# A change to a kernel

A Trainium2 kernel in Tile for eight cores. Each change is traced through the code before it is run; then its result is given, and at the end why.

## The inputs

From the reference program:

~~~python
kernel_name = 'mk_adj_ffn_d1_adj_r2_0c1cb7'
~~~

The reference program's inputs, by name, type and shape, before any split over the cores:

~~~text
x: bfloat16 [8192, 128]
adj: bfloat16 [8192, 8192]
L0_gnn_W: bfloat16 [128, 128]
L0_ffn_W_fx: bfloat16 [512, 128]
L0_ffn_b_fx: bfloat16 [512]
L0_ffn_W_x: bfloat16 [512, 128]
L0_ffn_b_x: bfloat16 [512]
L0_ffn_W_slice: bfloat16 [64, 64]
L0_ffn_b_slice: bfloat16 [64]
L0_ffn_temperature: bfloat16 [1, 8, 1, 1]
L0_ffn_hy_in_w: bfloat16 [1168, 512]
L0_ffn_hy_conv_w: bfloat16 [640, 3]
L0_ffn_hy_conv_b: bfloat16 [640]
L0_ffn_hy_dt_bias: bfloat16 [8]
L0_ffn_hy_A_log: bfloat16 [8]
L0_ffn_hy_D: bfloat16 [8]
L0_ffn_hy_fcD_w: bfloat16 [8, 512]
L0_ffn_hy_norm_w: bfloat16 [512]
L0_ffn_hy_out_w: bfloat16 [512, 512]
L0_ffn_out_w: bfloat16 [128, 512]
L0_ffn_out_b: bfloat16 [128]
~~~

## The kernel

This version passes the check below.

~~~python
import numpy as np
import concourse.bass as bass
import concourse.tile as tile
from concourse import mybir
B = mybir.dt.bfloat16
F = mybir.dt.float32
U = mybir.dt.uint32
ACT = mybir.ActivationFunctionType
ALU = mybir.AluOpType
AX = mybir.AxisListType
GROUPS = [list(range(8))]
def input_shard_spec():
    rows = ("core_a", "core_b", "hbm")
    return {"x": (rows, None), "adj": (rows, None)}
def _consts():
    p = np.arange(128)
    ident = np.eye(128)
    e4 = (p[:, None] % 32 == np.arange(32)[None, :])
    half = p // 64
    r = p % 64
    same = half[:, None] == half[None, :]
    fw = half == 0
    lm = same & np.where(fw[:, None], r[:, None] > r[None, :], r[:, None] < r[None, :])
    t = np.arange(64)
    rm = np.where(fw[:, None], r[:, None] <= t[None, :] - 1, r[:, None] >= t[None, :] + 1)
    id2 = r[:, None] == t[None, :]
    sel = np.zeros((128, 128))
    sel[0] = 1
    sel[32] = 1
    parts = [ident, e4, lm, rm, same, id2, sel]
    offs, o = [], 0
    for a in parts:
        offs.append((o, o + a.shape[1]))
        o += a.shape[1]
    return np.concatenate([a.astype(np.float32) for a in parts], axis=1), offs
def kernel(tc, ins, outs):
    nc = tc.nc
    w = {k[7:] if k.startswith("L0_ffn_") else k: v for k, v in ins.items()}
    x, adj, out = ins["x"], ins["adj"], outs[0]
    cnp, offs = _consts()
    NCON = cnp.shape[1]
    ctab = nc.inline_tensor(np.ascontiguousarray(cnp))
    KB = 1024
    with (
        tc.sbuf_pool(name="const", bufs=1) as cp,
        tc.sbuf_pool(name="keep", bufs=1) as kp,
        tc.sbuf_pool(name="big", bufs=1) as bigp,
        tc.sbuf_pool(name="stg", bufs=6) as stg,
        tc.psum_pool(name="psy", bufs=1) as psy,
        tc.psum_pool(name="psw", bufs=4) as psw,
        tc.psum_pool(name="psd", bufs=1) as psd,
    ):
        nc.scalar.preload_act_table_set("natural_log_exp_and_others")
        Sall = [kp.tile([128, 8, 128], B, name=f"Sall{t}") for t in range(8)]
        Urecv = kp.tile([128, 8, 264], B, name="Urecv")
        AT = [bigp.tile([128, 32, 128], U, name=f"AT{t}", offset=16 * KB * t) for t in range(8)]
        adjv = adj.rearrange("(q p t) (R s c) -> t q s p R c", q=4, p=32, t=8, R=8, s=4)
        tiles = {}
        def issue(g):
            if g >= 32:
                return
            t, q = g // 4, g % 4
            st = stg.tile([128, 2048], B, name="st")
            tiles[g] = st
            for s in range(4):
                eng = nc.gpsimd if s == 3 else nc.sync
                eng.dma_start(out=st[32 * s:32 * s + 32, :].rearrange("p (R c) -> p R c", R=8), in_=adjv[t, q, s])
        xo = kp.tile([128, 8, 128], B, name="xo")
        nc.scalar.dma_start(out=xo[:], in_=x.rearrange("(p t) d -> p t d", t=8))
        con = cp.tile([128, NCON], F, name="con")
        nc.scalar.dma_start(out=con[:], in_=ctab[:, :])
        for g in range(5):
            issue(g)
        conb = cp.tile([128, NCON], B, name="conb")
        def cf(i):
            return con[:, offs[i][0]:offs[i][1]]
        def cb(i):
            return conb[:, offs[i][0]:offs[i][1]]
        identb, e4f, lmf, rmf, rmb = cb(0), cf(1), cf(2), cf(3), cb(3)
        samef, id2f, selb = cf(4), cf(5), cb(6)
        onesb = cp.tile([128, 128], B, name="onesb")
        nc.vector.memset(onesb[:], 1.0)
        onesf = cp.tile([128, 1], F, name="onesf")
        nc.vector.memset(onesf[:], 1.0)
        o32 = cp.tile([128, 1], F, name="o32")
        nc.vector.memset(o32[:], 1.0 / 32)
        r512 = cp.tile([128, 1], B, name="r512")
        nc.vector.memset(r512[:], 1.0 / 512)
        epsb = cp.tile([128, 1], F, name="epsb")
        nc.vector.memset(epsb[:], 1e-5)
        cm = tc.collective(replica_groups=GROUPS, shared_outs=[s[:] for s in Sall] + [Urecv[:]], sems=9)
        cc = cm.__enter__()
        mv1 = kp.tile([128, 8, 2], F, name="mv1")
        for t in range(8):
            bs = cp.tile([128, 6], F, name="bs", bufs=2)
            nc.vector.bn_stats(bs[:], xo[:, t, :])
            nc.vector.bn_aggr(mv1[:, t, :], bs[:])
        nc.vector.tensor_copy(conb[:], con[:])
        negid = cp.tile([128, 128], B, name="negid")
        nc.vector.tensor_scalar(out=negid[:], in0=cf(0), scalar1=-1.0, scalar2=None, op0=ALU.mult)
        lr1 = kp.tile([128, 8], F, name="lr1")
        nc.scalar.activation(lr1[:], mv1[:, :, 1], ACT.Ln, bias=epsb[:])
        nc.vector.tensor_scalar(out=lr1[:], in0=lr1[:], scalar1=-0.5, scalar2=None, op0=ALU.mult)
        def load(name, shape, ap, eng=None):
            tl = cp.tile(shape, B, name=name)
            (eng or nc.gpsimd).dma_start(out=tl[:], in_=ap)
            return tl
        W = {}
        def row(ap, n):
            return ap.rearrange("(o c) -> o c", o=1)
        loads = [
            ("Wn", [128, 128], ins["L0_gnn_W"][:, :]),
            ("wx", [128, 4, 128], w["W_x"].rearrange("(k p) d -> p k d", p=128)),
            ("ws2", [64, 2, 64], w["W_slice"][:, :].unsqueeze(1).to_broadcast([64, 2, 64])),
            ("tmpb", [128, 8], w["temperature"].rearrange("a h b c -> (a b) (h c)").to_broadcast([128, 8])),
            ("bxc", [128, 4], w["b_x"].rearrange("(k p) -> p k", p=128)),
            ("bsl", [1, 2, 64], row(w["b_slice"], 64).unsqueeze(1).to_broadcast([1, 2, 64])),
            ("wfx", [128, 4, 128], w["W_fx"].rearrange("(k p) d -> p k d", p=128)),
            ("bfx", [128, 512], row(w["b_fx"], 512).to_broadcast([128, 512])),
            ("obr", [128, 128], row(w["out_b"], 128).to_broadcast([128, 128])),
            ("ow", [128, 512], w["out_w"][:, :]),
            ("fcn", [8, 512], w["hy_fcD_w"][:, :]),
            ("nwb", [128, 4], w["hy_norm_w"].rearrange("(k p) -> p k", p=128)),
            ("cwx", [128, 4, 3], w["hy_conv_w"][0:512, :].rearrange("(k p) t -> p k t", p=128)),
            ("cwy", [64, 2, 3], w["hy_conv_w"][512:640, :].rearrange("(k p) t -> p k t", p=64)),
            ("convb", [1, 640], row(w["hy_conv_b"], 640)),
            ("dtb", [1, 8], row(w["hy_dt_bias"], 8)),
            ("drow", [1, 8], row(w["hy_D"], 8)),
            ("alog", [128, 8], row(w["hy_A_log"], 8).to_broadcast([128, 8])),
        ]
        def emit_loads(n):
            for _ in range(n):
                if loads:
                    nm, shp, ap = loads.pop(0)
                    W[nm] = load(nm, shp, ap)
        WT = cp.tile([128, 128], B, name="WT")
        Wl = cp.tile([128, 8, 64], B, name="Wl")
        bcr = cp.tile([128, 512], B, name="bcr")
        WfxT = cp.tile([128, 4, 128], B, name="WfxT")
        owbd = cp.tile([128, 4, 2, 128], B, name="owbd")
        wsbd = cp.tile([128, 2, 64], B, name="wsbd")
        rtemp = cp.tile([128, 8], F, name="rtemp")
        fc8 = cp.tile([128, 4, 8], B, name="fc8")
        nwf = cp.tile([128, 4], F, name="nwf")
        cwf = cp.tile([128, 6, 3], F, name="cwf")
        drep = cp.tile([1, 8, 64], B, name="drep")
        Arow = cp.tile([128, 8], F, name="Arow")
        def prep_f():
            for k in range(6):
                pn = 128 if k < 4 else 64
                nc.gpsimd.tensor_tensor(out=dia[0:pn, k, :, 0:pn], in0=identb[0:pn, 0:pn].unsqueeze(1).to_broadcast([pn, 3, pn]),
                                        in1=cwf[0:pn, k, :].unsqueeze(2).to_broadcast([pn, 3, pn]), op=ALU.mult)
        def prep_a():
            pw = psw.tile([128, 1024], B, name="pw", tag="w")
            nc.tensor.transpose(pw[:, 0:128], W["Wn"][:], identb)
            nc.tensor.transpose(pw[:, 128:192], W["ws2"][:].rearrange("p a b -> p (a b)"), identb[0:64, 0:64])
            nc.scalar.copy(WT[:], pw[:, 0:128])
            nc.gpsimd.memset(wsbd[:], 0.0)
            for a in range(2):
                nc.scalar.copy(wsbd[64 * a:64 * a + 64, a, :], pw[64 * a:64 * a + 64, 128:192])
            nc.vector.tensor_scalar(out=rtemp[:], in0=W["tmpb"][:], scalar1=1e-6, scalar2=None, op0=ALU.max)
            nc.vector.reciprocal(rtemp[:], rtemp[:])
        def prep_b():
            wsf = wsbd[:].rearrange("p a g -> p (a g)")
            pwl = psw.tile([128, 512], F, name="pwl", tag="w")
            for j in range(4):
                nc.tensor.matmul(pwl[:, 128 * j:128 * j + 128], W["wx"][:, j, :], wsf, start=True, stop=True, skip_group_check=True)
            nc.vector.tensor_tensor(out=Wl[:], in0=pwl[:].rearrange("p (h g) -> p h g", h=8), in1=rtemp[:].unsqueeze(2).to_broadcast([128, 8, 64]), op=ALU.mult)
        def prep_c():
            wsf = wsbd[:].rearrange("p a g -> p (a g)")
            pbc = psw.tile([128, 512], F, name="pbc", tag="w")
            for j in range(4):
                nc.tensor.matmul(pbc[0:1, 128 * j:128 * j + 128], W["bxc"][:, j:j + 1], wsf, start=True, stop=False, skip_group_check=True)
                nc.tensor.matmul(pbc[0:1, 128 * j:128 * j + 128], onesb[0:1, 0:1], W["bsl"][:].rearrange("p a g -> p (a g)"), start=False, stop=True, skip_group_check=True)
            bcf = cp.tile([1, 8, 64], F, name="bcf")
            nc.vector.tensor_tensor(out=bcf[:], in0=pbc[0:1, :].rearrange("p (h g) -> p h g", h=8), in1=rtemp[0:1, :].unsqueeze(2).to_broadcast([1, 8, 64]), op=ALU.mult)
            nc.gpsimd.memset(bcr[:], 0.0)
            bcf2 = bcf[:].rearrange("p h g -> p (h g)")
            nc.gpsimd.tensor_copy(bcr[0:1, :], bcf2)
            nc.gpsimd.tensor_tensor(out=bcr[32:33, :], in0=bcf2, in1=bcr[0:1, :], op=ALU.subtract)
        def prep_d():
            pw = psw.tile([128, 1024], B, name="pw", tag="w")
            for k in range(4):
                nc.tensor.transpose(pw[:, 128 * k:128 * k + 128], W["wfx"][:, k, :], identb)
            nc.scalar.copy(WfxT[:].rearrange("p k d -> p (k d)"), pw[:, 0:512])
        def prep_e():
            pw = psw.tile([128, 1024], B, name="pw", tag="w")
            for k in range(4):
                nc.tensor.transpose(pw[:, 128 * k:128 * k + 128], W["ow"][:, 128 * k:128 * k + 128], identb)
            for k in range(4):
                nc.tensor.transpose(pw[:, 512 + 8 * k:520 + 8 * k], W["fcn"][:, 128 * k:128 * k + 128], identb[0:8, 0:8])
            nc.gpsimd.memset(owbd[:], 0.0)
            for a in range(2):
                nc.scalar.copy(owbd[64 * a:64 * a + 64, :, a, :], pw[64 * a:64 * a + 64, 0:512].rearrange("p (k d) -> p k d", k=4))
            nc.scalar.copy(fc8[:].rearrange("p k h -> p (k h)"), pw[:, 512:544])
            nc.gpsimd.tensor_copy(nwf[:], W["nwb"][:])
            nc.gpsimd.tensor_copy(cwf[:, 0:4, :], W["cwx"][:])
            nc.gpsimd.tensor_copy(cwf[0:64, 4:6, :], W["cwy"][:])
            nc.gpsimd.tensor_copy(drep[:], W["drow"][:].unsqueeze(2).to_broadcast([1, 8, 64]))
            nc.vector.tensor_scalar(out=Arow[:], in0=W["alog"][:], scalar1=80.0, scalar2=None, op0=ALU.min)
            nc.scalar.activation(Arow[:], Arow[:], ACT.Exp)
        yps = [psy.tile([128, 512], F, name=f"yps{h}") for h in range(2)]
        dis = kp.tile([128, 8], F, name="dis")
        ldg = kp.tile([128, 8], F, name="ldg")
        def mm(i, tj, R):
            nc.tensor.matmul(yps[i // 4][:, 128 * (i % 4):128 * (i % 4) + 128], Sall[tj][:, R, :],
                             AT[i][:].bitcast(B).rearrange("p k (i r) -> p k i r", r=2)[:, 4 * R + tj // 2, :, tj % 2],
                             start=False, stop=False, skip_group_check=True)
        pend = []
        fin = {}
        sent = {}
        LAG, CHUNK = 5, 26
        def emit_mm(n, slot):
            k = 0
            while k < len(pend) and n > 0:
                if pend[k][0] <= slot:
                    mm(*pend.pop(k)[1:])
                    n -= 1
                else:
                    k += 1
        def rowsum(t, q, st):
            if q < 3:
                j1 = kp.tile([128, 2048], B, name="j1")
                nc.scalar.activation(j1[:], st, ACT.Copy, accum_out=fin[t][:, q:q + 1])
            elif t < 7:
                j2 = kp.tile([128, 2048], B, name="j2")
                nc.vector.tensor_scalar(out=j2[:], in0=st, scalar1=1.0, scalar2=0.0, op0=ALU.mult, op1=ALU.add, accum_out=fin[t][:, 3:4])
            else:
                j1 = kp.tile([128, 2048], B, name="j1")
                j2 = kp.tile([128, 2048], B, name="j2")
                nc.scalar.activation(j1[:, 0:896], st[:, 0:896], ACT.Copy, accum_out=fin[t][:, 3:4])
                nc.vector.tensor_scalar(out=j2[:, 0:1152], in0=st[:, 896:2048], scalar1=1.0, scalar2=0.0, op0=ALU.mult, op1=ALU.add, accum_out=fin[t][:, 4:5])
        def finish(t, slot):
            degp = fin.pop(t)
            dps = psd.tile([128, 1], F, name="dps")
            for q in range(4):
                o_ = dps[32 * q:32 * q + 32, :]
                last = t == 7 and q == 3
                nc.tensor.matmul(o_, e4f, degp[:, q:q + 1], start=True, stop=not last)
                if last:
                    nc.tensor.matmul(o_, e4f, degp[:, 4:5], start=False, stop=True)
            nc.scalar.activation(ldg[:, t:t + 1], dps[:], ACT.Ln, bias=onesf[:])
            rsd = kp.tile([128, 1], F, name="rsd", bufs=2)
            nc.scalar.activation(rsd[:], ldg[:, t:t + 1], ACT.Exp, scale=-0.5, bias=lr1[:, t:t + 1])
            S = kp.tile([128, 128], B, name="S", bufs=2)
            nc.vector.tensor_scalar(out=S[:], in0=xo[:, t, :], scalar1=mv1[:, t, 0:1], scalar2=rsd[:], op0=ALU.subtract, op1=ALU.mult)
            inc = cc.remote_dma_broadcast_einops(Sall[t][:], S[:], remote_sem=cc.sems[t], repeat="R p f -> S p R f")
            cc.wait_inc(cc.sems[t], inc, acquire=[Sall[t][:]])
            sent[t] = slot
            if t < 7:
                own(t, S)
                for tj in range(t):
                    pend.extend((max(slot, sent[tj] + LAG), t, tj, R) for R in range(8))
                pend.extend((slot + LAG, i, t, R) for R in range(8) for i in range(t + 1))
            return S
        def own(t, S):
            nc.tensor.matmul(yps[t // 4][:, 128 * (t % 4):128 * (t % 4) + 128], S[:], identb,
                             start=(t % 4 == 0), stop=False, skip_group_check=True)
        preps = {(2, 3): [prep_a], (3, 3): [prep_b], (4, 3): [prep_c], (5, 3): [prep_d], (6, 3): [prep_e]}
        ET = mybir.EngineType
        with tc.manual_schedule(engines={ET.PE, ET.Activation, ET.DVE, ET.Pool, ET.SP}):
            for slot in range(32):
                t, q = slot // 4, slot % 4
                issue(slot + 5)
                st = tiles[slot][:]
                if t not in fin:
                    fin[t] = kp.tile([128, 5], F, name="degp", bufs=3)
                if q == 3:
                    rowsum(t, q, st)
                nc.vector.transpose(AT[t][:, :, 32 * q:32 * q + 32].rearrange("p (R b) i -> p R b i", b=4),
                                    st.bitcast(U).rearrange("p (R i b) -> p R b i", R=8, b=4))
                if q == 0 and t > 0:
                    finish(t - 1, slot)
                if q < 3:
                    rowsum(t, q, st)
                if slot < 31:
                    emit_mm(CHUNK, slot)
                for f in preps.get((t, q), []):
                    f()
                if slot > 0:
                    emit_loads(2 if slot < 9 else 1)
            emit_mm(12, 31)
            S7 = finish(7, 31)
            inst = []
            for k0, n in ((0, 4), (4, 4), (8, 1)):
                s_ = stg.tile([128, 4, 512], B, name="wst", tag="st")
                nc.gpsimd.dma_start(out=s_[:, 0:n, :], in_=w["hy_in_w"][128 * k0:128 * (k0 + n), :].rearrange("(k p) c -> p k c", p=128))
                inst.append(s_)
            nc.gpsimd.dma_start(out=s_[0:16, 1, :], in_=w["hy_in_w"][1152:1168, :])
            hyo = stg.tile([128, 4, 512], B, name="wst", tag="st")
            nc.gpsimd.dma_start(out=hyo[:], in_=w["hy_out_w"].rearrange("(k p) c -> p k c", p=128))
            for tj in range(7):
                pend.extend((31, 7, tj, R) for R in range(8))
            emit_mm(1000, 40)
            own(7, S7)
        nc.scalar.activation(dis[:], ldg[:], ACT.Exp, scale=-0.5)
        off = [0]
        def bt(shape, dt, name):
            sz = {B: 2, F: 4}[dt]
            n = sz
            for s_ in shape[1:]:
                n *= s_
            o_ = off[0]
            off[0] += (n + 31) // 32 * 32
            return bigp.tile(shape, dt, name=name, offset=o_)
        def ring(n, shape, dt, name):
            tl = [bt(shape, dt, f"{name}{i}") for i in range(n)]
            return lambda i: tl[i % n]
        yTr = ring(3, [128, 128], B, "yT")
        rlr = ring(3, [128, 128], F, "rl")
        x1 = [bt([128, 128], F, f"x1_{t}") for t in range(8)]
        xn2 = [bt([128, 128], B, f"xn2_{t}") for t in range(8)]
        xTr = ring(8, [128, 128], B, "xT")
        if off[0] > 16 * KB:
            raise AssertionError(off[0])
        off[0] = 16 * KB
        exr = ring(3, [128, 8, 64], B, "ex")
        sw = [bt([128, 512], B, f"sw{t}") for t in range(8)]
        off[0] = 32 * KB
        inwT = [bt([128, 4, 1024 if a == 0 else 144], B, f"inwT{a}") for a in range(2)]
        off[0] = 48 * KB
        swT = bt([128, 4, 8, 128], B, "swT")
        st_sb = bt([128, 512], B, "st_sb")
        Us = bt([128, 264], B, "Us")
        off[0] = 64 * KB
        Fm = bt([128, 4, 2, 512], B, "Fm")
        dia = bt([128, 6, 3, 128], B, "dia")
        off[0] = 80 * KB
        x1b = bt([128, 8, 128], F, "x1b")
        os_ = bt([128, 8, 128], B, "os_")
        stp = psd.tile([128, 512], F, name="stp", tag="stp")
        pu = psd.tile([128, 260], F, name="dps", tag="dps")
        mv2 = kp.tile([128, 8, 2], F, name="mv2")
        rs2 = kp.tile([128, 8], F, name="rs2")
        seq = [0, 4, 1, 5, 2, 6, 3, 7]
        def stage_a(n):
            t = seq[n]
            yT = yTr(n)
            nc.scalar.copy(yT[:], yps[t // 4][:, 128 * (t % 4):128 * (t % 4) + 128])
            po = psw.tile([128, 128], F, name="po", tag="w")
            nc.tensor.matmul(po[:], yT[:], WT[:], start=True, stop=True)
            rl = rlr(n)
            nc.scalar.activation(rl[:], po[:], ACT.Relu, scale=dis[:, t:t + 1])
            nc.gpsimd.tensor_tensor(out=x1[t][:], in0=rl[:], in1=xo[:, t, :], op=ALU.add)
        def stage_b(n):
            t = seq[n]
            bs = kp.tile([128, 6], F, name="bs2", bufs=3)
            nc.vector.bn_stats(bs[:], x1[t][:])
            nc.vector.bn_aggr(mv2[:, t, :], bs[:])
            nc.scalar.activation(rs2[:, t:t + 1], mv2[:, t, 1:2], ACT.Ln, bias=epsb[:])
            nc.scalar.activation(rs2[:, t:t + 1], rs2[:, t:t + 1], ACT.Exp, scale=-0.5)
            nc.vector.tensor_scalar(out=xn2[t][:], in0=x1[t][:], scalar1=mv2[:, t, 0:1], scalar2=rs2[:, t:t + 1], op0=ALU.subtract, op1=ALU.mult)
            pt = psw.tile([128, 128], B, name="pt", tag="w")
            nc.tensor.transpose(pt[:], xn2[t][:], identb)
            nc.scalar.copy(xTr(n)[:], pt[:])
        pls = {}
        def stage_c(n):
            t = seq[n]
            pl = psw.tile([128, 8, 64], F, name="pl", tag="w")
            pls[n] = pl
            plf = pl[:].rearrange("p h g -> p (h g)")
            nc.tensor.matmul(plf, xTr(n)[:], Wl[:].rearrange("p h g -> p (h g)"), start=True, stop=False)
            nc.tensor.matmul(plf, selb, bcr[:], start=False, stop=True)
            mx = kp.tile([128, 8], B, name="mx", bufs=3)
            nc.vector.tensor_reduce(out=mx[:], in_=pl[:], op=ALU.max, axis=AX.X)
            nc.tensor.matmul(pl[:], negid[:], mx[:].unsqueeze(2).to_broadcast([128, 8, 64]), start=False, stop=True, skip_group_check=True)
            ex = exr(n)
            nc.scalar.activation(ex[:], pl[:], ACT.Exp)
        def stage_d(n):
            t = seq[n]
            ex = exr(n)
            sm = kp.tile([128, 8], F, name="sm", bufs=3)
            nc.vector.tensor_reduce(out=sm[:], in_=ex[:], op=ALU.add, axis=AX.X)
            nc.vector.reciprocal(sm[:], sm[:])
            nc.gpsimd.tensor_tensor(out=sw[t][:].rearrange("p (h g) -> p h g", h=8), in0=ex[:], in1=sm[:].unsqueeze(2).to_broadcast([128, 8, 64]), op=ALU.mult)
        def stage_e(n):
            t = seq[n]
            nc.tensor.matmul(stp[:], xn2[t][:], sw[t][:], start=(n == 0), stop=(n == 7))
            for h in range(8):
                pa = 64 * (h % 2)
                nc.tensor.matmul(pu[pa:pa + 64, 64 * (h // 2):64 * (h // 2) + 64], W["bfx"][:, 64 * h:64 * h + 64], sw[t][:, 64 * h:64 * h + 64],
                                 start=(n == 0 and h < 2), stop=False, skip_group_check=True)
            for j in range(4):
                nc.tensor.matmul(pu[:, 256 + j:257 + j], sw[t][:, 128 * j:128 * j + 128], onesb[:, 0:1], start=False, stop=False, skip_group_check=True)
        def prep_inw(kt):
            pw = psw.tile([128, 1024], B, name="pw", tag="w")
            if kt < 4:
                for k in range(8):
                    nc.tensor.transpose(pw[:, 128 * k:128 * k + 128], inst[k // 4][:, k % 4, 128 * kt:128 * kt + 128], identb)
                nc.scalar.copy(inwT[0][:, kt, :], pw[:])
            else:
                for k in range(4):
                    nc.tensor.transpose(pw[:, 144 * k:144 * k + 128], inst[2][:, 0, 128 * k:128 * k + 128], identb)
                    nc.tensor.transpose(pw[:, 144 * k + 128:144 * k + 144], inst[2][0:16, 1, 128 * k:128 * k + 128], identb[0:16, 0:16])
                nc.scalar.copy(inwT[1][:].rearrange("p k c -> p (k c)"), pw[:, 0:576])
        for n in range(8):
            t = seq[n]
            for R in range(8):
                mm(t, 7, R)
            if n > 0:
                stage_a(n - 1)
            if n > 2:
                stage_b(n - 3)
        stage_a(7)
        pb, pc, pd_, pe_ = 5, 0, 0, 0
        for n in range(8):
            stage_c(n)
            if n + 5 < 8:
                stage_b(n + 5)
            if n > 0:
                stage_d(n - 1)
            if n > 1:
                stage_e(n - 2)
            if 2 <= n < 7:
                prep_inw(n - 2)
        stage_d(7)
        stage_e(6)
        stage_e(7)
        nc.vector.tensor_copy(st_sb[:, 0:256], stp[:, 0:256])
        nc.scalar.copy(st_sb[:, 256:512], stp[:, 256:512])
        for h in range(8):
            pa = 64 * (h % 2)
            nc.tensor.matmul(pu[pa:pa + 64, 64 * (h // 2):64 * (h // 2) + 64], WfxT[:].rearrange("p k d -> p (k d)")[:, 64 * h:64 * h + 64], st_sb[:, 64 * h:64 * h + 64], start=False, stop=True, skip_group_check=True)
        nc.vector.tensor_copy(Us[:, 0:260], pu[:])
        nc.vector.tensor_tensor(out=Us[:, 260:264], in0=pu[:, 256:260], in1=Us[:, 256:260], op=ALU.subtract)
        inc = cc.remote_dma_broadcast_einops(Urecv[:], Us[:], remote_sem=cc.sems[8], repeat="R p f -> S p R f")
        cc.wait_inc(cc.sems[8], inc, acquire=[Urecv[:]])
        cm.__exit__(None, None, None)
        prep_f()
        for kt in range(4):
            for jh in range(2):
                pf = psw.tile([128, 2, 2, 128], F, name="pf", tag="w")
                for j in range(2):
                    nc.tensor.matmul(pf[:, j, :, :], hyo[:, 2 * jh + j, 128 * kt:128 * kt + 128], owbd[:, 2 * jh + j, :, :], start=True, stop=True, skip_group_check=True)
                nc.scalar.activation(Fm[:, kt, :, 256 * jh:256 * jh + 256].rearrange("p a (j d) -> p j a d", j=2), pf[:], ACT.Copy, scale=nwf[:, kt:kt + 1])
        for j in range(4):
            pt = psw.tile([128, 1024], B, name="pt2", tag="w")
            for t in range(8):
                nc.tensor.transpose(pt[:, 128 * t:128 * t + 128], sw[t][:, 128 * j:128 * j + 128], identb)
            nc.vector.tensor_copy(swT[:, j, :, :].rearrange("p t i -> p (t i)"), pt[:])
        for t in range(8):
            nc.gpsimd.tensor_tensor(out=x1b[:, t, :], in0=x1[t][:], in1=W["obr"][:], op=ALU.add)
        class wk:
            @staticmethod
            def tile(shape, dt, name, bufs=1):
                return bt(shape, dt, name)
        off[0] = 86 * KB
        if True:
            pus = psw.tile([128, 4, 64], F, name="pus", tag="w")
            pusf = pus[:].rearrange("p j g -> p (j g)")
            for R in range(8):
                nc.tensor.matmul(pusf, identb, Urecv[:, R, 0:256], start=(R == 0), stop=(R == 7))
            sn = wk.tile([128, 4], F, name="sn")
            nc.vector.tensor_reduce(out=sn[:], in_=Urecv[:, :, 256:264].rearrange("p r (l j) -> p j r l", l=2), op=ALU.add, axis=AX.XY)
            nc.vector.tensor_scalar(out=sn[:], in0=sn[:], scalar1=1e-5, scalar2=None, op0=ALU.add)
            nc.vector.reciprocal(sn[:], sn[:])
            dg = wk.tile([128, 4, 64], F, name="dg")
            nc.vector.tensor_tensor(out=dg[:], in0=id2f.unsqueeze(1).to_broadcast([128, 4, 64]), in1=sn[:].unsqueeze(2).to_broadcast([128, 4, 64]), op=ALU.mult)
            prp = psw.tile([128, 4, 64], F, name="prp", tag="w")
            nc.tensor.matmul(prp[:].rearrange("p j g -> p (j g)"), samef, dg[:].rearrange("p j g -> p (j g)"), start=True, stop=True)
            rep = wk.tile([128, 4, 64], F, name="rep")
            nc.scalar.copy(rep[:], prp[:])
            uT = wk.tile([128, 4, 64], B, name="uT")
            nc.vector.tensor_tensor(out=uT[:], in0=pus[:], in1=rep[:], op=ALU.mult)
            dtb, convb = W["dtb"], W["convb"]
            pdt = psd.tile([128, 8], F, name="dps", tag="dps")
            for d in range(2):
                o_ = pdt[64 * d:64 * d + 64, :]
                for kt in range(4):
                    nc.tensor.matmul(o_, uT[:, kt, :], inwT[1][:, kt, 128 + 8 * d:136 + 8 * d], start=(kt == 0), stop=False, skip_group_check=True)
                nc.tensor.matmul(o_, onesb[0:1, 0:64], dtb[:], start=False, stop=True, skip_group_check=True)
            px0 = psw.tile([128, 6, 64], F, name="px0", tag="w")
            for k in range(6):
                for kt in range(4):
                    if k < 4:
                        lh, n = inwT[0][:, kt, 512 + 128 * k:640 + 128 * k], 128
                    else:
                        lh, n = inwT[1][:, kt, 64 * (k - 4):64 * (k - 4) + 64], 64
                    nc.tensor.matmul(px0[0:n, k, :], lh, uT[:, kt, :], start=(kt == 0), stop=(kt == 3), skip_group_check=True)
            xb = wk.tile([128, 6, 66], B, name="xb", bufs=1)
            nc.gpsimd.memset(xb[:], 0.0)
            nc.scalar.copy(xb[0:64, 4:6, 2:66], px0[0:64, 4:6, :])
            nc.vector.tensor_copy(xb[:, 0:4, 2:66], px0[:, 0:4, :])
            pz = psw.tile([128, 4, 64], F, name="pz", tag="w")
            for k in range(4):
                for kt in range(4):
                    nc.tensor.matmul(pz[:, k, :], inwT[0][:, kt, 128 * k:128 * k + 128], uT[:, kt, :], start=(kt == 0), stop=(kt == 3), skip_group_check=True)
            pxb = psw.tile([128, 6, 64], F, name="pxb", tag="w")
            for k in (4, 5, 0, 1, 2, 3):
                lo, n = (128 * k, 128) if k < 4 else (512 + 64 * (k - 4), 64)
                for tap in range(3):
                    nc.tensor.matmul(pxb[0:n, k, :], dia[0:n, k, tap, 0:n], xb[0:n, k, tap:tap + 64], start=(tap == 0), stop=False, skip_group_check=True)
                nc.tensor.matmul(pxb[0:n, k, :], convb[:, lo:lo + n], onesb[0:1, 0:64], start=False, stop=True, skip_group_check=True)
            def sig(dst, src):
                nc.scalar.activation(dst, src, ACT.Exp, scale=-1.0)
                nc.scalar.activation(dst, dst, ACT.Ln, bias=onesf[0:dst.shape[0], :])
                nc.scalar.activation(dst, dst, ACT.Exp, scale=-1.0)
            nab = wk.tile([128, 8], F, name="nab")
            dtm = wk.tile([128, 8], F, name="dtm")
            nc.vector.tensor_scalar(out=dtm[:], in0=pdt[:], scalar1=0.0, scalar2=None, op0=ALU.max)
            nc.vector.scalar_tensor_tensor(out=nab[:], in0=dtm[:], scalar=-2.0, in1=pdt[:], op0=ALU.mult, op1=ALU.add)
            nc.scalar.activation(nab[:], nab[:], ACT.Exp)
            nc.scalar.activation(nab[:], nab[:], ACT.Ln, bias=onesf[:])
            dt = wk.tile([128, 8], F, name="dt")
            nc.vector.tensor_tensor(out=dt[:], in0=nab[:], in1=dtm[:], op=ALU.add)
            ar = wk.tile([128, 8], F, name="ar")
            nc.vector.tensor_tensor(out=ar[:], in0=dt[:], in1=Arow[:], op=ALU.mult)
            nc.vector.tensor_scalar(out=ar[:], in0=ar[:], scalar1=110.0, scalar2=None, op0=ALU.min)
            ra = wk.tile([128, 8, 64], F, name="ra")
            nc.vector.tensor_tensor(out=ra[:], in0=rmf.unsqueeze(1).to_broadcast([128, 8, 64]), in1=ar[:].unsqueeze(2).to_broadcast([128, 8, 64]), op=ALU.mult)
            pe = psw.tile([128, 8, 64], F, name="pe", tag="w")
            nc.tensor.matmul(pe[:].rearrange("p h t -> p (h t)"), lmf, ra[:].rearrange("p h t -> p (h t)"), start=True, stop=True)
            dec = wk.tile([128, 8, 64], B, name="dec")
            nc.scalar.activation(dec[:], pe[:], ACT.Exp, scale=-1.0)
            xs = wk.tile([128, 4, 2, 64], B, name="xs")
            bc = wk.tile([64, 2, 68], B, name="bcT")
            nc.vector.memset(bc[:], 0.0)
            e = wk.tile([128, 6, 64], F, name="sie")
            sig(e[0:64, 4:6, :], pxb[0:64, 4:6, :])
            sig(e[:, 0:4, :], pxb[:, 0:4, :])
            nc.vector.tensor_tensor(out=bc[:, :, 2:66], in0=pxb[0:64, 4:6, :], in1=e[0:64, 4:6, :], op=ALU.mult)
            nc.vector.tensor_tensor(out=xs[:, :, 0, :], in0=pxb[:, 0:4, :], in1=e[:, 0:4, :], op=ALU.mult)
            nc.vector.tensor_copy(xs[:, :, 1, :], xs[:, :, 0, :])
            pg = psd.tile([128, 64], F, name="stp", tag="stp")
            nc.tensor.matmul(pg[0:64, :], bc[:, 0, 2:66], bc[:, 1, 1:65], start=True, stop=True, skip_group_check=True)
            nc.tensor.matmul(pg[64:128, :], bc[:, 0, 2:66], bc[:, 1, 3:67], start=True, stop=True, skip_group_check=True)
            gm = wk.tile([128, 64], B, name="gm")
            nc.vector.tensor_tensor(out=gm[:], in0=pg[:], in1=rmf, op=ALU.mult)
            MT = wk.tile([128, 8, 64], B, name="MT")
            nc.vector.tensor_tensor(out=MT[:], in0=dec[:], in1=gm[:].unsqueeze(1).to_broadcast([128, 8, 64]), op=ALU.mult)
            pxn = psw.tile([128, 512], B, name="pxn", tag="w")
            for k in range(4):
                nc.tensor.transpose(pxn[:, 128 * k:128 * k + 128], xs[:, k, :, :].rearrange("p a t -> p (a t)"), identb)
            xdt = wk.tile([128, 8, 64], B, name="xdt")
            nc.vector.tensor_tensor(out=xdt[:], in0=pxn[:].rearrange("p (h c) -> p h c", h=8), in1=dt[:].unsqueeze(2).to_broadcast([128, 8, 64]), op=ALU.mult)
            pfc = psw.tile([128, 4, 64], F, name="pfc", tag="w")
            for k in range(4):
                for kt in range(4):
                    for a in range(2):
                        nc.tensor.matmul(pfc[64 * a:64 * a + 64, k, :], fc8[:, kt, 2 * k + a:2 * k + a + 1].to_broadcast([128, 64]), xs[:, kt, 0, :], start=(kt == 0), stop=False, skip_group_check=True)
                nc.tensor.matmul(pfc[:, k, :], drep[:, 2 * k:2 * k + 2, :].rearrange("p a c -> p (a c)"), onesb[0:1, 0:64], start=False, stop=True, skip_group_check=True)
            zs = wk.tile([128, 4, 64], F, name="zs")
            sig(zs[:], pz[:])
            nc.vector.tensor_tensor(out=zs[:], in0=pz[:], in1=zs[:], op=ALU.mult)
            py = psy.tile([128, 4, 64], F, name="yps0", tag="yps0")
            for h in range(8):
                pa = 64 * (h % 2)
                nc.tensor.matmul(py[pa:pa + 64, h // 2, :], xdt[:, h, :], MT[:, h, :], start=True, stop=True, skip_group_check=True)
            ys = wk.tile([128, 4, 64], F, name="ys")
            nc.vector.tensor_tensor(out=ys[:], in0=pfc[:], in1=xs[:, :, 0, :], op=ALU.mult)
            nc.vector.tensor_tensor(out=ys[:], in0=py[:], in1=ys[:], op=ALU.add)
            yg = wk.tile([128, 4, 64], B, name="yg")
            nc.vector.tensor_tensor(out=yg[:], in0=ys[:], in1=zs[:], op=ALU.mult)
            sq = wk.tile([128, 4, 2, 64], B, name="sq")
            for d in range(2):
                nc.scalar.activation(sq[:, :, d, :], yg[:], ACT.Square)
            prs = psd.tile([128, 8], F, name="dps", tag="dps")
            for kt in range(4):
                nc.tensor.matmul(prs[:, 0:1], sq[:, kt, :, :].rearrange("p a t -> p (a t)"), r512[:], start=(kt == 0), stop=(kt == 3))
            rs3 = wk.tile([128, 1], F, name="rs3")
            nc.scalar.activation(rs3[:], prs[:, 0:1], ACT.Ln, bias=epsb[:])
            nc.scalar.activation(rs3[:], rs3[:], ACT.Exp, scale=-0.5)
            pm = psw.tile([128, 512], F, name="pm", tag="w")
            for kt in range(4):
                for par in range(2):
                    nc.tensor.matmul(pm[64 * par:64 * par + 64, :], yg[:, kt, :], Fm[:, kt, par, :], start=(kt == 0), stop=(kt == 3), skip_group_check=True)
            Ms = wk.tile([128, 4, 128], B, name="Ms")
            nc.vector.tensor_scalar(out=Ms[:].rearrange("p j d -> p (j d)"), in0=pm[:], scalar1=rs3[:], scalar2=None, op0=ALU.mult)
            for hf in range(2):
                pq = psw.tile([128, 4, 128], F, name="pq", tag="w")
                for t4 in range(4):
                    for j in range(4):
                        nc.tensor.matmul(pq[:, t4, :], swT[:, j, 4 * hf + t4, :], Ms[:, j, :], start=(j == 0), stop=(j == 3), skip_group_check=True)
                nc.vector.tensor_tensor(out=os_[:, 4 * hf:4 * hf + 4, :], in0=pq[:], in1=x1b[:, 4 * hf:4 * hf + 4, :], op=ALU.add)
            orecv = bigp.tile([128, 8, 1024], B, name="orecv", offset=112 * KB)
            _gather(tc, nc, os_, orecv, out)
def _gather(tc, nc, Os, orecv, out):
    with tc.collective(replica_groups=GROUPS, shared_outs=[orecv[:]], sems=1) as c2:
        inc = c2.remote_dma_broadcast_einops(orecv[:], Os[:].rearrange("p t d -> p (t d)"), remote_sem=c2.sems[0], repeat="R p f -> S p R f")
        c2.wait_inc(c2.sems[0], inc, acquire=[orecv[:]])
    ov = out.rearrange("(R p t) d -> R p (t d)", R=8, t=8)
    for R in range(8):
        [nc.sync, nc.scalar][R % 2].dma_start(out=ov[R], in_=orecv[:, R, :])
~~~

## The check

Each version is built for the chip and then run in the instruction-level simulator with its race detector on. The run must end, and the outputs must be finite and agree with the reference within bounds. A version can fail by a data race, a semaphore race, a deadlock, NaN or inf, wrong values, a read of memory that it has not written, or a refusal by the build. The simulator fills memory that was never written with NaN and refuses most reads of bytes that still belong to an earlier tile. Tile gives a tile its slot at its first write; tiles of one tag take their slots in the order in which the code first writes them, while other ready work may be reordered; a deadlock over slots is found when the kernel is built. The race detector takes semaphore waits and drains, with what follows from them, as order. Queue order serves between TensorE's matmuls and transposes, except in the row-tile case below; on another engine it does not order a compute instruction's write after an earlier compute instruction's read, whatever the distance. It also counts as data races, when nothing orders them, two engines on one PSUM bank and 32-partition quadrant, reads included; two matmuls from different row tiles of one tiling mode into one bank and quadrant; and two Pool instructions in which different Q7 cores both read or both write the same 16 partitions, the cores being counted from each operand's start partition. A wait on an engine's compute instruction covers its earlier compute instructions. Most reads of SBUF or PSUM bytes last written under another tensor's name are refused, padding included.

## Change 1, to the kernel above

~~~diff
--- before.py
+++ after.py
@@ -47,7 +47,7 @@
         tc.sbuf_pool(name="big", bufs=1) as bigp,
         tc.sbuf_pool(name="stg", bufs=6) as stg,
         tc.psum_pool(name="psy", bufs=1) as psy,
-        tc.psum_pool(name="psw", bufs=4) as psw,
+        tc.psum_pool(name="psw", bufs=2) as psw,
         tc.psum_pool(name="psd", bufs=1) as psd,
     ):
         nc.scalar.preload_act_table_set("natural_log_exp_and_others")
@@ -219,12 +219,12 @@
                 else:
                     k += 1
         def rowsum(t, q, st):
-            if q < 3:
+            if q < 3 and not (t == 7 and q == 2):
                 j1 = kp.tile([128, 2048], B, name="j1")
                 nc.scalar.activation(j1[:], st, ACT.Copy, accum_out=fin[t][:, q:q + 1])
-            elif t < 7:
+            elif t < 7 or q == 2:
                 j2 = kp.tile([128, 2048], B, name="j2")
-                nc.vector.tensor_scalar(out=j2[:], in0=st, scalar1=1.0, scalar2=0.0, op0=ALU.mult, op1=ALU.add, accum_out=fin[t][:, 3:4])
+                nc.vector.tensor_scalar(out=j2[:], in0=st, scalar1=1.0, scalar2=0.0, op0=ALU.mult, op1=ALU.add, accum_out=fin[t][:, q:q + 1])
             else:
                 j1 = kp.tile([128, 2048], B, name="j1")
                 j2 = kp.tile([128, 2048], B, name="j2")
@@ -265,13 +265,16 @@
                 st = tiles[slot][:]
                 if t not in fin:
                     fin[t] = kp.tile([128, 5], F, name="degp", bufs=3)
-                if q == 3:
+                if t == 7 and q == 2:
+                    rowsum(7, 2, st)
+                    rowsum(7, 3, tiles[31][:])
+                if q == 3 and t < 7:
                     rowsum(t, q, st)
                 nc.vector.transpose(AT[t][:, :, 32 * q:32 * q + 32].rearrange("p (R b) i -> p R b i", b=4),
                                     st.bitcast(U).rearrange("p (R i b) -> p R b i", R=8, b=4))
                 if q == 0 and t > 0:
                     finish(t - 1, slot)
-                if q < 3:
+                if q < 3 and slot != 30:
                     rowsum(t, q, st)
                 if slot < 31:
                     emit_mm(CHUNK, slot)
@@ -281,14 +284,6 @@
                     emit_loads(2 if slot < 9 else 1)
             emit_mm(12, 31)
             S7 = finish(7, 31)
-            inst = []
-            for k0, n in ((0, 4), (4, 4), (8, 1)):
-                s_ = stg.tile([128, 4, 512], B, name="wst", tag="st")
-                nc.gpsimd.dma_start(out=s_[:, 0:n, :], in_=w["hy_in_w"][128 * k0:128 * (k0 + n), :].rearrange("(k p) c -> p k c", p=128))
-                inst.append(s_)
-            nc.gpsimd.dma_start(out=s_[0:16, 1, :], in_=w["hy_in_w"][1152:1168, :])
-            hyo = stg.tile([128, 4, 512], B, name="wst", tag="st")
-            nc.gpsimd.dma_start(out=hyo[:], in_=w["hy_out_w"].rearrange("(k p) c -> p k c", p=128))
             for tj in range(7):
                 pend.extend((31, 7, tj, R) for R in range(8))
             emit_mm(1000, 40)
@@ -306,74 +301,92 @@
         def ring(n, shape, dt, name):
             tl = [bt(shape, dt, f"{name}{i}") for i in range(n)]
             return lambda i: tl[i % n]
+        inw = bt([128, 10, 512], B, "inw")
+        hyo = bt([128, 4, 512], B, "hyo")
+        nc.sync.dma_start(out=inw[:, 0:9, :], in_=w["hy_in_w"][0:1152, :].rearrange("(k p) c -> p k c", p=128))
+        nc.sync.dma_start(out=inw[0:16, 9, :], in_=w["hy_in_w"][1152:1168, :])
+        nc.sync.dma_start(out=hyo[:], in_=w["hy_out_w"].rearrange("(k p) c -> p k c", p=128))
+        off[0] = 64 * KB
         yTr = ring(3, [128, 128], B, "yT")
         rlr = ring(3, [128, 128], F, "rl")
         x1 = [bt([128, 128], F, f"x1_{t}") for t in range(8)]
         xn2 = [bt([128, 128], B, f"xn2_{t}") for t in range(8)]
         xTr = ring(8, [128, 128], B, "xT")
-        if off[0] > 16 * KB:
-            raise AssertionError(off[0])
         off[0] = 16 * KB
         exr = ring(3, [128, 8, 64], B, "ex")
         sw = [bt([128, 512], B, f"sw{t}") for t in range(8)]
+        off[0] = 80 * KB
+        inwT = [bt([128, 4, 1024 if a == 0 else 144], B, f"inwT{a}") for a in range(2)]
+        x1b = bt([128, 8, 128], F, "x1b")
+        os_ = bt([128, 8, 128], B, "os_")
+        off[0] = 96 * KB
+        Fm = bt([128, 4, 2, 512], B, "Fm")
+        dia = bt([128, 6, 3, 128], B, "dia")
         off[0] = 32 * KB
-        inwT = [bt([128, 4, 1024 if a == 0 else 144], B, f"inwT{a}") for a in range(2)]
-        off[0] = 48 * KB
         swT = bt([128, 4, 8, 128], B, "swT")
         st_sb = bt([128, 512], B, "st_sb")
         Us = bt([128, 264], B, "Us")
-        off[0] = 64 * KB
-        Fm = bt([128, 4, 2, 512], B, "Fm")
-        dia = bt([128, 6, 3, 128], B, "dia")
-        off[0] = 80 * KB
-        x1b = bt([128, 8, 128], F, "x1b")
-        os_ = bt([128, 8, 128], B, "os_")
+        hyoff = off[0]
         stp = psd.tile([128, 512], F, name="stp", tag="stp")
         pu = psd.tile([128, 260], F, name="dps", tag="dps")
         mv2 = kp.tile([128, 8, 2], F, name="mv2")
         rs2 = kp.tile([128, 8], F, name="rs2")
         seq = [0, 4, 1, 5, 2, 6, 3, 7]
-        def stage_a(n):
-            t = seq[n]
-            yT = yTr(n)
-            nc.scalar.copy(yT[:], yps[t // 4][:, 128 * (t % 4):128 * (t % 4) + 128])
-            po = psw.tile([128, 128], F, name="po", tag="w")
-            nc.tensor.matmul(po[:], yT[:], WT[:], start=True, stop=True)
-            rl = rlr(n)
-            nc.scalar.activation(rl[:], po[:], ACT.Relu, scale=dis[:, t:t + 1])
-            nc.gpsimd.tensor_tensor(out=x1[t][:], in0=rl[:], in1=xo[:, t, :], op=ALU.add)
-        def stage_b(n):
+        def mvs(n):
+            t = seq[n]
+            for R in range(8):
+                mm(t, 7, R)
+        pos, pls, pts = {}, {}, {}
+        def yT_(n):
+            t = seq[n]
+            nc.scalar.copy(yTr(n)[:], yps[t // 4][:, 128 * (t % 4):128 * (t % 4) + 128])
+        def W_(n):
+            pos[n] = psw.tile([128, 128], F, name="po", tag="w")
+            nc.tensor.matmul(pos[n][:], yTr(n)[:], WT[:], start=True, stop=True)
+        def relu_(n):
+            nc.scalar.activation(rlr(n)[:], pos.pop(n)[:], ACT.Relu, scale=dis[:, seq[n]:seq[n] + 1])
+        def add_(n):
+            t = seq[n]
+            nc.gpsimd.tensor_tensor(out=x1[t][:], in0=rlr(n)[:], in1=xo[:, t, :], op=ALU.add)
+        def bn_(n):
             t = seq[n]
             bs = kp.tile([128, 6], F, name="bs2", bufs=3)
             nc.vector.bn_stats(bs[:], x1[t][:])
             nc.vector.bn_aggr(mv2[:, t, :], bs[:])
+        def rstd_(n):
+            t = seq[n]
             nc.scalar.activation(rs2[:, t:t + 1], mv2[:, t, 1:2], ACT.Ln, bias=epsb[:])
             nc.scalar.activation(rs2[:, t:t + 1], rs2[:, t:t + 1], ACT.Exp, scale=-0.5)
+        def xn_(n):
+            t = seq[n]
             nc.vector.tensor_scalar(out=xn2[t][:], in0=x1[t][:], scalar1=mv2[:, t, 0:1], scalar2=rs2[:, t:t + 1], op0=ALU.subtract, op1=ALU.mult)
-            pt = psw.tile([128, 128], B, name="pt", tag="w")
-            nc.tensor.transpose(pt[:], xn2[t][:], identb)
-            nc.scalar.copy(xTr(n)[:], pt[:])
-        pls = {}
-        def stage_c(n):
-            t = seq[n]
-            pl = psw.tile([128, 8, 64], F, name="pl", tag="w")
+        def T_(n):
+            pts[n] = psw.tile([128, 128], B, name="pt", tag="w")
+            nc.tensor.transpose(pts[n][:], xn2[seq[n]][:], identb)
+        def xT_(n):
+            nc.scalar.copy(xTr(n)[:], pts.pop(n)[:])
+        def logit_(n):
+            pl = psw.tile([128, 8, 64], F, name="pl")
             pls[n] = pl
             plf = pl[:].rearrange("p h g -> p (h g)")
             nc.tensor.matmul(plf, xTr(n)[:], Wl[:].rearrange("p h g -> p (h g)"), start=True, stop=False)
             nc.tensor.matmul(plf, selb, bcr[:], start=False, stop=True)
-            mx = kp.tile([128, 8], B, name="mx", bufs=3)
-            nc.vector.tensor_reduce(out=mx[:], in_=pl[:], op=ALU.max, axis=AX.X)
-            nc.tensor.matmul(pl[:], negid[:], mx[:].unsqueeze(2).to_broadcast([128, 8, 64]), start=False, stop=True, skip_group_check=True)
-            ex = exr(n)
-            nc.scalar.activation(ex[:], pl[:], ACT.Exp)
-        def stage_d(n):
-            t = seq[n]
-            ex = exr(n)
-            sm = kp.tile([128, 8], F, name="sm", bufs=3)
-            nc.vector.tensor_reduce(out=sm[:], in_=ex[:], op=ALU.add, axis=AX.X)
-            nc.vector.reciprocal(sm[:], sm[:])
-            nc.gpsimd.tensor_tensor(out=sw[t][:].rearrange("p (h g) -> p h g", h=8), in0=ex[:], in1=sm[:].unsqueeze(2).to_broadcast([128, 8, 64]), op=ALU.mult)
-        def stage_e(n):
+        mxs = {}
+        def max_(n):
+            mxs[n] = kp.tile([128, 8], B, name="mx", bufs=3)
+            nc.vector.tensor_reduce(out=mxs[n][:], in_=pls[n][:], op=ALU.max, axis=AX.X)
+        def neg_(n):
+            nc.tensor.matmul(pls[n][:], negid[:], mxs.pop(n)[:].unsqueeze(2).to_broadcast([128, 8, 64]), start=False, stop=True, skip_group_check=True)
+        def exp_(n):
+            nc.scalar.activation(exr(n)[:], pls.pop(n)[:], ACT.Exp)
+        sms = {}
+        def sum_(n):
+            sms[n] = kp.tile([128, 8], F, name="sm", bufs=3)
+            nc.vector.tensor_reduce(out=sms[n][:], in_=exr(n)[:], op=ALU.add, axis=AX.X)
+            nc.vector.reciprocal(sms[n][:], sms[n][:])
+        def norm_(n):
+            nc.gpsimd.tensor_tensor(out=sw[seq[n]][:].rearrange("p (h g) -> p h g", h=8), in0=exr(n)[:], in1=sms.pop(n)[:].unsqueeze(2).to_broadcast([128, 8, 64]), op=ALU.mult)
+        def stat_(n):
             t = seq[n]
             nc.tensor.matmul(stp[:], xn2[t][:], sw[t][:], start=(n == 0), stop=(n == 7))
             for h in range(8):
@@ -382,40 +395,32 @@
                                  start=(n == 0 and h < 2), stop=False, skip_group_check=True)
             for j in range(4):
                 nc.tensor.matmul(pu[:, 256 + j:257 + j], sw[t][:, 128 * j:128 * j + 128], onesb[:, 0:1], start=False, stop=False, skip_group_check=True)
-        def prep_inw(kt):
-            pw = psw.tile([128, 1024], B, name="pw", tag="w")
+        pws = {}
+        def inwt_(kt):
+            pw = psy.tile([128, 1024], B, name="pwi", tag=f"yps{kt % 2}")
+            pws[kt] = pw
             if kt < 4:
                 for k in range(8):
-                    nc.tensor.transpose(pw[:, 128 * k:128 * k + 128], inst[k // 4][:, k % 4, 128 * kt:128 * kt + 128], identb)
+                    nc.tensor.transpose(pw[:, 128 * k:128 * k + 128], inw[:, k, 128 * kt:128 * kt + 128], identb)
+            else:
+                for k in range(4):
+                    nc.tensor.transpose(pw[:, 144 * k:144 * k + 128], inw[:, 8, 128 * k:128 * k + 128], identb)
+                    nc.tensor.transpose(pw[:, 144 * k + 128:144 * k + 144], inw[0:16, 9, 128 * k:128 * k + 128], identb[0:16, 0:16])
+        def inwc_(kt):
+            pw = pws.pop(kt)
+            if kt < 4:
                 nc.scalar.copy(inwT[0][:, kt, :], pw[:])
             else:
-                for k in range(4):
-                    nc.tensor.transpose(pw[:, 144 * k:144 * k + 128], inst[2][:, 0, 128 * k:128 * k + 128], identb)
-                    nc.tensor.transpose(pw[:, 144 * k + 128:144 * k + 144], inst[2][0:16, 1, 128 * k:128 * k + 128], identb[0:16, 0:16])
                 nc.scalar.copy(inwT[1][:].rearrange("p k c -> p (k c)"), pw[:, 0:576])
-        for n in range(8):
-            t = seq[n]
-            for R in range(8):
-                mm(t, 7, R)
-            if n > 0:
-                stage_a(n - 1)
-            if n > 2:
-                stage_b(n - 3)
-        stage_a(7)
-        pb, pc, pd_, pe_ = 5, 0, 0, 0
-        for n in range(8):
-            stage_c(n)
-            if n + 5 < 8:
-                stage_b(n + 5)
-            if n > 0:
-                stage_d(n - 1)
-            if n > 1:
-                stage_e(n - 2)
-            if 2 <= n < 7:
-                prep_inw(n - 2)
-        stage_d(7)
-        stage_e(6)
-        stage_e(7)
+        with tc.manual_schedule(engines={ET.PE, ET.Activation, ET.DVE, ET.Pool}):
+            for n in range(15):
+                for f, lag in ((yT_, 1), (logit_, 4), (neg_, 5), (exp_, 5), (W_, 1), (relu_, 1), (sum_, 6), (norm_, 6), (add_, 1), (stat_, 7), (mvs, 0),
+                               (bn_, 2), (rstd_, 2), (xn_, 3), (T_, 3), (max_, 4), (xT_, 3)):
+                    if 0 <= n - lag < 8:
+                        f(n - lag)
+                if 9 <= n < 14:
+                    inwt_(n - 9)
+                    inwc_(n - 9)
         nc.vector.tensor_copy(st_sb[:, 0:256], stp[:, 0:256])
         nc.scalar.copy(st_sb[:, 256:512], stp[:, 256:512])
         for h in range(8):
@@ -434,7 +439,7 @@
                     nc.tensor.matmul(pf[:, j, :, :], hyo[:, 2 * jh + j, 128 * kt:128 * kt + 128], owbd[:, 2 * jh + j, :, :], start=True, stop=True, skip_group_check=True)
                 nc.scalar.activation(Fm[:, kt, :, 256 * jh:256 * jh + 256].rearrange("p a (j d) -> p j a d", j=2), pf[:], ACT.Copy, scale=nwf[:, kt:kt + 1])
         for j in range(4):
-            pt = psw.tile([128, 1024], B, name="pt2", tag="w")
+            pt = psw.tile([128, 1024], B, name="pt2", tag="pl")
             for t in range(8):
                 nc.tensor.transpose(pt[:, 128 * t:128 * t + 128], sw[t][:, 128 * j:128 * j + 128], identb)
             nc.vector.tensor_copy(swT[:, j, :, :].rearrange("p t i -> p (t i)"), pt[:])
@@ -444,9 +449,9 @@
             @staticmethod
             def tile(shape, dt, name, bufs=1):
                 return bt(shape, dt, name)
-        off[0] = 86 * KB
+        off[0] = hyoff
         if True:
-            pus = psw.tile([128, 4, 64], F, name="pus", tag="w")
+            pus = psy.tile([128, 4, 64], F, name="pus", tag="yps1")
             pusf = pus[:].rearrange("p j g -> p (j g)")
             for R in range(8):
                 nc.tensor.matmul(pusf, identb, Urecv[:, R, 0:256], start=(R == 0), stop=(R == 7))
@@ -456,7 +461,7 @@
             nc.vector.reciprocal(sn[:], sn[:])
             dg = wk.tile([128, 4, 64], F, name="dg")
             nc.vector.tensor_tensor(out=dg[:], in0=id2f.unsqueeze(1).to_broadcast([128, 4, 64]), in1=sn[:].unsqueeze(2).to_broadcast([128, 4, 64]), op=ALU.mult)
-            prp = psw.tile([128, 4, 64], F, name="prp", tag="w")
+            prp = psw.tile([128, 4, 64], F, name="prp", tag="pl")
             nc.tensor.matmul(prp[:].rearrange("p j g -> p (j g)"), samef, dg[:].rearrange("p j g -> p (j g)"), start=True, stop=True)
             rep = wk.tile([128, 4, 64], F, name="rep")
             nc.scalar.copy(rep[:], prp[:])
@@ -469,7 +474,7 @@
                 for kt in range(4):
                     nc.tensor.matmul(o_, uT[:, kt, :], inwT[1][:, kt, 128 + 8 * d:136 + 8 * d], start=(kt == 0), stop=False, skip_group_check=True)
                 nc.tensor.matmul(o_, onesb[0:1, 0:64], dtb[:], start=False, stop=True, skip_group_check=True)
-            px0 = psw.tile([128, 6, 64], F, name="px0", tag="w")
+            px0 = psy.tile([128, 6, 64], F, name="px0", tag="yps0")
             for k in range(6):
                 for kt in range(4):
                     if k < 4:
@@ -481,11 +486,11 @@
             nc.gpsimd.memset(xb[:], 0.0)
             nc.scalar.copy(xb[0:64, 4:6, 2:66], px0[0:64, 4:6, :])
             nc.vector.tensor_copy(xb[:, 0:4, 2:66], px0[:, 0:4, :])
-            pz = psw.tile([128, 4, 64], F, name="pz", tag="w")
+            pz = psw.tile([128, 4, 64], F, name="pz", tag="pl")
             for k in range(4):
                 for kt in range(4):
                     nc.tensor.matmul(pz[:, k, :], inwT[0][:, kt, 128 * k:128 * k + 128], uT[:, kt, :], start=(kt == 0), stop=(kt == 3), skip_group_check=True)
-            pxb = psw.tile([128, 6, 64], F, name="pxb", tag="w")
+            pxb = psy.tile([128, 6, 64], F, name="pxb", tag="yps1")
             for k in (4, 5, 0, 1, 2, 3):
                 lo, n = (128 * k, 128) if k < 4 else (512 + 64 * (k - 4), 64)
                 for tap in range(3):
@@ -508,7 +513,7 @@
             nc.vector.tensor_scalar(out=ar[:], in0=ar[:], scalar1=110.0, scalar2=None, op0=ALU.min)
             ra = wk.tile([128, 8, 64], F, name="ra")
             nc.vector.tensor_tensor(out=ra[:], in0=rmf.unsqueeze(1).to_broadcast([128, 8, 64]), in1=ar[:].unsqueeze(2).to_broadcast([128, 8, 64]), op=ALU.mult)
-            pe = psw.tile([128, 8, 64], F, name="pe", tag="w")
+            pe = psw.tile([128, 8, 64], F, name="pe", tag="pl")
             nc.tensor.matmul(pe[:].rearrange("p h t -> p (h t)"), lmf, ra[:].rearrange("p h t -> p (h t)"), start=True, stop=True)
             dec = wk.tile([128, 8, 64], B, name="dec")
             nc.scalar.activation(dec[:], pe[:], ACT.Exp, scale=-1.0)
@@ -560,7 +565,7 @@
             rs3 = wk.tile([128, 1], F, name="rs3")
             nc.scalar.activation(rs3[:], prs[:, 0:1], ACT.Ln, bias=epsb[:])
             nc.scalar.activation(rs3[:], rs3[:], ACT.Exp, scale=-0.5)
-            pm = psw.tile([128, 512], F, name="pm", tag="w")
+            pm = psw.tile([128, 512], F, name="pm", tag="pl")
             for kt in range(4):
                 for par in range(2):
                     nc.tensor.matmul(pm[64 * par:64 * par + 64, :], yg[:, kt, :], Fm[:, kt, par, :], start=(kt == 0), stop=(kt == 3), skip_group_check=True)
~~~

### Trace

1. The diff, hunk by hunk.
 - `psw` goes from `bufs=4` to `bufs=2`; a second tag `pl` appears in that pool.
 - `rowsum`: (t=7, q=2) moves to the DVE branch, whose accumulator column becomes `q:q+1`.
 - Slot loop: at slot 30 both `rowsum(7, 2)` and `rowsum(7, 3, tiles[31])` run; slot 31 runs none.
 - The `wst` staging loads in `stg` are removed; `inw` and `hyo` become `bigp` tiles from offset 0, loaded by `nc.sync`.
 - `bigp` offsets move: `yT`, `rl`, `x1`, `xn2`, `xT` to 64 KB; `ex`, `sw` stay at 16 KB; `inwT`, `x1b`, `os_` to 80 KB; `Fm`, `dia` to 96 KB; `swT`, `st_sb`, `Us` to 32 KB, with the tail's work tiles after them.
 - Stages a to e are split into small functions under a second `manual_schedule` for PE, Activation, DVE and Pool, 15 ticks.
 - `prep_inw` becomes `inwt_`/`inwc_` on tags `yps0`/`yps1`.
 - Tail PSUM tiles move to tags `yps0`, `yps1` and `pl`.

2. PSUM count. `psy` has two tags of one bank; `psw` has `w` and `pl` at two each; `psd` has `dps` and `stp`. That is 2 + 4 + 2 = 8 banks, and the largest tile ([128, 512] F, or [128, 1024] B) is 2 KiB. The Trainium skill's page on PSUM gives 8 banks of 2 KiB. It fits.

3. Row sums. Which columns of `fin[7]` reach `finish(7)`? Columns 0 and 1 come from ACT at slots 28 and 29, column 2 from DVE at slot 30, and columns 3 and 4 from the `else` branch at slot 30. `finish` reads `degp[:, q:q+1]` for q = 0..3 and `degp[:, 4:5]`; all five are written. For t < 7 the DVE branch is reached with q = 3, so `q:q+1` is the old `3:4`.

4. Does slot 30 wait for a tile that cannot arrive? `issue(slot + 5)` creates tile 31 at slot 26. With six `st` slots it takes the one of tile 25, whose last read is at slot 25. No wait runs backwards, and slot 31 still transposes `tiles[31]`.

5. PSUM rotation in the 15 ticks. In tick n, `logit_(n-4)` takes a `pl` slot while `pl(n-5)` is live; `pl(n-6)` was popped and read by `exp_` in tick n-1. Two slots serve. On `w`, `po` is written and read by `W_`, `relu_`, then `pt` by `T_`, `xT_`, in one tick. `inwt_(0)` at tick 9 takes `yps0`, last read by `yT_(6)` at tick 7; `inwt_(1)` at tick 10 takes `yps1`, last read by `yT_(7)` at tick 8. These close.

6. Who owns the bytes under the new `bigp` tiles? `AT[t]` is [128, 32, 128] U, 16384 bytes per partition at `offset=16 * KB * t`, so AT[0] covers 0 to 16 KB, AT[1] 16 to 32 KB, AT[4] 64 to 80 KB, with no gap. Each AT[t] is still read after the main loop by `mm(t, 7, R)` in `mvs`. With `seq = [0, 4, 1, 5, 2, 6, 3, 7]` the last reads are: AT[0] tick 0, AT[4] tick 1, AT[1] tick 2, AT[5] tick 3, AT[2] tick 4, AT[6] tick 5, AT[3] tick 6, AT[7] tick 7.

7. `inw` at 0: 10 × 512 × 2 = 10240 bytes, then `hyo` 4096, total 14336, inside AT[0]. Its DMA stands in the code before `mvs(0)`. Is that a cycle? A tile takes its place at its first write, and the space is free only when every accessor of the old tile is done, here `mvs(0)` on PE at tick 0. The DMA is on `nc.sync`; SP is not in the second schedule's engine set, so it can be held. PE at tick 0 does only `mvs(0)` and needs nothing from `inw`; `inwt_(0)` reads it at tick 9. No cycle.

8. `yT` at 64 KB: three [128, 128] B tiles from byte 65536, the first bytes of AT[4]. First write: `yT_(0)`, `nc.scalar.copy(yTr(n)[:], ...)`, at tick 1 (lag 1). Last read of AT[4]: `mvs(1)`, since `seq[1]` is 4, also at tick 1 (lag 0). Which comes first in tick 1? The tuple reads `(yT_, 1), (logit_, 4), (neg_, 5), (exp_, 5), (W_, 1), (relu_, 1), ..., (add_, 1), (stat_, 7), (mvs, 0)`. So the order in tick 1 is `yT_(0)`, `W_(0)`, `relu_(0)`, `add_(0)`, `mvs(1)`.

9. Waits in tick 1, by engine, with PE and Activation both held to code order by `manual_schedule`.
 - Activation: `yT_(0)` needs the space of AT[4], hence the release of AT[4], hence `mm(4, 7, R)` for R = 0..7.
 - PE: after `mvs(0)` comes `W_(0)`, `nc.tensor.matmul(pos[n][:], yTr(n)[:], WT[:], ...)`, which needs the data of `yT_(0)`.
 - PE: only then comes `mvs(1)`, which holds the reads that release AT[4].
 So `yT_(0)` waits for `mvs(1)`, `mvs(1)` stands behind `W_(0)`, and `W_(0)` waits for `yT_(0)`. The ring closes.

10. Can something open the ring? PE's ability to run ahead covers only LDWEIGHTS; the Trainium skill's page on TensorE says matmuls stay in program order, and the manual order fixes the sequence at build anyway. Is AT[4] perhaps read for the last time earlier? `finish(7)` is special: `if t < 7` adds the pairs for tj < 7, so column block 7 of i = 0..6 is left to `mvs`, and `pend.extend((31, 7, tj, R)...)` concerns i = 7 only. `mm(4, 7, R)` therefore does read AT[4] at `4 * R + 3`, in tick 1. In the earlier code the same tiles stood at offset 0 over AT[0], and `stage_a(0)` came after the `mm` of n = 0 and n = 1, so the ring did not exist there.

11. The other regions. `rl` and `x1` also lie over AT[4] and first appear at tick 1 before `mvs(1)`, the same fault. `ex` at 16 KB is written at tick 5, AT[1] free at tick 2. `inwT` at 80 KB is written from tick 9, AT[5] free at tick 3; 9344 + 4096 + 2048 = 15488 bytes fits 16 KB. `Fm`, `dia` (12800 bytes) over AT[6] and `swT` over AT[2] are written after the ticks. The work tiles start at 32768 + 9760 = 42528 and need about 17 KB, ending before 64 KB. The tail's PSUM reassignments (`pt2`, `prp`, `pz`, `pe`, `pm` on `pl`; `pus`, `pxb` on `yps1`; `px0`, `py` on `yps0`) each wait only on readers that do not depend on the newcomer.

12. Weighing. The row-sum move, the bank count and the rotations close. The placement of `yT` over AT[4] combined with `yT_`, `W_` ahead of `mvs` in the tick gives a cycle between Activation and PE at tick 1, on every schedule, as both orders are fixed. A read of overwritten AT[4] bytes would arise only if the new tile took its place without waiting for the accessors, which the release rule excludes. The forecast is a deadlock over tile space, found when the kernel is built.

Verdict before the run: it deadlocks (chance of passing: 4 in 100).

### Result

The version deadlocked.

~~~text
concourse.bass_interp.DeadlockException: Deadlock detected!
Tile xb_1749 (needed by I-1750, InstMemset from kernel.py::486) is waiting for a slot of tag 'offset=45120 bytes=800 bufs=1 align_bytes=32' of pool 'big' (bufs=1); live tiles on the bytes of that tag's free slots: AT2_128.
Tile bcT_1813 (needed by I-1814, InstMemset from kernel.py::522) is waiting for a slot of tag 'offset=50144 bytes=288 bufs=1 align_bytes=32' of pool 'big' (bufs=1); live tiles on the bytes of that tag's free slots: AT3_129.
Tile dia_1163 (needed by I-1606, InstTensorTensor from kernel.py::151) is waiting for a slot of tag 'offset=106496 bytes=4608 bufs=1 align_bytes=32' of pool 'big' (bufs=1); live tiles on the bytes of that tag's free slots: AT6_132.
Tile yT0_1117 (needed by I-1181, InstTensorCopy from kernel.py::342) is waiting for a slot of tag 'offset=65536 bytes=256 bufs=1 align_bytes=32' of pool 'big' (bufs=1); live tiles on the bytes of that tag's free slots: AT4_130.
If tiles on the same bytes must be live at the same time, give one of them other bytes, for example with offset= or a larger ring window.
Core 0, ins I-1183, InstMatmult from kernel.py::345 deadlocked waiting for instruction I-1181, InstTensorCopy from kernel.py::342 to complete in instruction I-1183
Core 0, ins I-1184, InstActivation from kernel.py::347 deadlocked waiting for instruction I-1183, InstMatmult from kernel.py::345 to complete in instruction I-1184
Core 0, ins I-1184, InstActivation from kernel.py::347 deadlocked waiting for instruction I-1181, InstTensorCopy from kernel.py::342 to start in instruction I-1184
Core 0, ins I-1185, InstTensorTensor from kernel.py::350 deadlocked waiting for instruction I-1184, InstActivation from kernel.py::347 to complete in instruction I-1185
Core 0, ins I-1186, InstMatmult from kernel.py::206 deadlocked waiting for instruction I-1183, InstMatmult from kernel.py::345 to start in instruction I-1186
[cut]
~~~

## Trying a fix

Step 9 found this ring. The message shows yT0_1117 waiting at offset 65536 for AT4_130, matmul I-1183 waiting for copy I-1181, and matmul I-1186 (line 206, `mm`) behind I-1183. `mvs` must precede `yT_` in the tick tuple, so PE issues the releasing reads first.

~~~diff
--- before.py
+++ after.py
@@ -415,5 +415,5 @@
         with tc.manual_schedule(engines={ET.PE, ET.Activation, ET.DVE, ET.Pool}):
             for n in range(15):
-                for f, lag in ((yT_, 1), (logit_, 4), (neg_, 5), (exp_, 5), (W_, 1), (relu_, 1), (sum_, 6), (norm_, 6), (add_, 1), (stat_, 7), (mvs, 0),
+                for f, lag in ((mvs, 0), (yT_, 1), (logit_, 4), (neg_, 5), (exp_, 5), (W_, 1), (relu_, 1), (sum_, 6), (norm_, 6), (add_, 1), (stat_, 7),
                                (bn_, 2), (rstd_, 2), (xn_, 3), (T_, 3), (max_, 4), (xT_, 3)):
                     if 0 <= n - lag < 8:
~~~

In tick 1 `mvs(1)` now needs only `Sall[7]` and AT4, so AT4 is released before `yT_(0)` and `W_(0)` need its bytes. AT1 is free at tick 2, before `ex` at tick 5. `mvs(n)` and `yT_(n-1)` use different `yps` banks, because `seq` alternates halves. The `w` and `pl` rotations keep their order. The remaining risk is a fault in the tail placements that the deadlock hid; the accounts of bytes and banks make it small. Chance of passing: 87 in 100.

The patched version passed the check.

The run confirms that `mvs` ahead of `yT_` opens the ring and that the tail placements hold no second fault for the check; it was not run on a chip. The patch cures the fault. It gives up issuing `logit_`, `neg_`, `W_` and `stat_` before the tick's `mvs`. The try's "must precede `yT_`" is stricter than the ring demands: `yT_` runs on Activation, so it is enough that PE meets `mvs` before `W_` (by the code, not run). By the code, `yT` behind `hyo` at byte 14336, over AT0, would serve too (not run).

## Why change 1 failed

The deciding rule is that a tile placed by offset gets its bytes only when the old tile's last use is over, and the message states it as waiting for a slot with a live tile on the bytes. Before the change, `stage_a(0)` followed the `mm` of n = 0 and n = 1 in the code. The waits of `xb`, `bcT` and `dia` only follow, since the last `mvs` of those tiles stand behind the stuck PE.

On a chip. The build stops while the instructions are being ordered, so no program exists and nothing reaches a chip.

The trace in hindsight. Steps 8 to 10 decided it, and the run of the patched version bears them out. The deadlock also settles step 10's doubt whether PE could run past `W_(0)`.

Three details of step 11 are false. "need about 17 KB": from 42528 the padded work tiles end at 58784, so 16256 bytes. "reassignments" includes "`py` on `yps0`", but `py` already had that tag and the diff leaves it alone.

Step 11 also calls `rl` and `x1` over AT4 "the same fault". Their first writes wait for AT4's release too, but nothing on PE before `mvs(1)` reads their data, so on their own they would wait and close no ring.

To carry over. When scratch tiles are moved onto the bytes of a tile still being read under a manual schedule, find the tick and the in-tick position of that tile's last read, and check that nothing which must run before that read needs, directly or through other waits, the new tile's data or anything that stands behind the new tile's first write on an engine held to code order.
